# A change to a kernel

A Trainium2 kernel in raw Bass. Each change is traced through the code before it is run; then its result is given, and at the end why.

## The inputs

From the reference program:

~~~python
kernel_name = 'mk_hybrid_d1_jaxref_r8_b96e72'
~~~

The reference program's inputs, by name, type and shape:

~~~text
L0_attn_a_input_data: float32 [16, 256, 128]
L0_attn_a_qk: float32 [128, 128]
L0_attn_a_ov: float32 [128, 128]
L0_attn_b_ln1_g: float32 [128]
L0_attn_b_ln1_b: float32 [128]
L0_attn_b_w_in: float32 [128, 512]
L0_attn_b_w_conv: float32 [256, 4]
L0_attn_b_b_conv: float32 [256]
L0_attn_b_w_xproj: float32 [256, 96]
L0_attn_b_w_dt: float32 [64, 256]
L0_attn_b_b_dt: float32 [256]
L0_attn_b_A_log: float32 [256, 16]
L0_attn_b_Dp: float32 [256]
L0_attn_b_w_out: float32 [256, 128]
L0_attn_b_ln2_g: float32 [128]
L0_attn_b_ln2_b: float32 [128]
L0_attn_b_w_ff1: float32 [128, 512]
L0_attn_b_b_ff1: float32 [512]
L0_attn_b_w_ff2: float32 [512, 128]
L0_attn_b_b_ff2: float32 [128]
L0_ffn_Wg: float32 [128, 8]
L0_ffn_W1: float32 [8, 128, 256]
L0_ffn_W2: float32 [8, 256, 128]
~~~

## The kernel

This version passes the check below. Parts that the changes do not touch are left out, as marked.

~~~python
from contextlib import ExitStack
import concourse.bass as bass
from concourse import mybir
P = 128
ALU = mybir.AluOpType
ACT = mybir.ActivationFunctionType
AX = mybir.AxisListType.X
F32 = mybir.dt.float32
BF16 = mybir.dt.bfloat16
I32 = mybir.dt.int32
EPS = 1e-5
MASKED = -1e30
TOP_BIT = 29
class Chain:
    def __init__(self, eng, sem):
        self.eng, self.sem = eng, sem
        self.base, self.i, self.per, self.trips, self.k = 0, None, 0, 0, 0
    def loop(self, i, per, trips):
        self.base += self.k
        self.i, self.per, self.trips, self.k = i, per, trips, 0
# ... lines 21 to 24 left out
    def step(self, ins):
        ins.then_inc(self.sem, 1)
        self.k += 1
    def wait(self):
        at = self.base + self.k
        self.eng.wait_ge(self.sem, at if self.i is None else self.i * self.per + at)
    def link(self, ins):
        self.step(ins)
        self.wait()
def hybrid_kernel(nc, x_in, qk, ov, ln1_g, ln1_b, w_in, w_conv, b_conv, w_xproj, w_dt, b_dt, A_log, Dp, w_out,
                  ln2_g, ln2_b, w_ff1, b_ff1, w_ff2, b_ff2, Wg, W1, W2, out, routed_in, routed_out):
    B, S, D = x_in.shape
    T = B * S
    NT = T // P
    E = Wg.shape[1]
    F = W1.shape[2]
    FC = F // P
    CAP = max(1, T // E)
    RT = (T + E * (P - 1)) // P
    DI, TAPS = w_conv.shape
    NB = DI // P
    N = A_log.shape[1]
    R = w_dt.shape[0]
    FF = w_ff1.shape[1]
    FFC = FF // P
    G = 512
    NG = T // G
    GT = G // P
    GB = G // S
    PAD = TAPS - 1
    SP_ = S + PAD
    BC3 = 3 * 2 * N
    assert NT * E == 256 and RT % 3 == 0 and BC3 == 96 and S == 2 * P
    with ExitStack() as ctx:
        def sb(name, shape, dt=F32):
            return ctx.enter_context(nc.sbuf_tensor(name, shape, dt))
        def sem(name):
            return ctx.enter_context(nc.semaphore(name))
        bank = [ctx.enter_context(nc.psum_tensor(f"bank{k}", [P, 512], F32)) for k in range(4)]
        decay_ps = ctx.enter_context(nc.psum_tensor("decay_ps", [P, 2, NB, G], F32))
        bank += [decay_ps[:, s, b, :] for s in range(2) for b in range(NB)]
        bank = [b[:, :] for b in bank]
        X = sb("X", [P, NT, D])
# ... lines 68 to 71 left out
        delta, du, xm, zs = r_delta, r_du, r_xm, r_zs
        W1s = r_du[:, 0, 0:E * F].rearrange("p (e f) -> p e f", e=E)
# ... lines 74 to 76 left out
        XA = r_delta[:, 0, :].rearrange("p (j d) -> p j d", j=NT)
# ... lines 78 to 84 left out
        def carve(at, *shape):
            n = 1
            for k in shape:
                n *= k
            names = " ".join("abcd"[:len(shape)])
            v = work[:, at:at + n]
            if len(shape) > 1:
                v = v.rearrange(f"p ({names}) -> p {names}", **dict(zip("abcd", shape)))
            return v
        xn_a = carve(0, 2, 2, P)
        xT_a = carve(512, 2, S)
        uv_a = carve(1024, 2, 512)
        sc_a = carve(2048, 2, 384)
        pr_a = carve(2816, 2, 384)
        pT_a = carve(3584, 2, 384)
        xs = carve(0, 2, GT, P)
        xsT = carve(1024, 2, G)
        pe = carve(2048, E, NT)
        prob = carve(2304, E, NT)
        fA = carve(2560, E, NT)
        fB = carve(2816, E, NT)
        fC = carve(3072, E, NT)
        incl = carve(3328, E, NT)
        sel = carve(3584, E, NT)
        tl = carve(3840, NT)
        xin = carve(4096, 3, P)
        rxT = carve(4480, 3, P)
        rh = carve(0, 3, F)
# ... lines 113 to 123 stand in the diff
        C_bc = carve(5120, 2, G)
        hT = carve(2048, FFC, G)
        ygs = carve(2048, 2, NB, G)
        ident = sb("ident", [P, P])
        ones_b = sb("ones_b", [P, P], BF16)
        below_b = sb("below_b", [P, P], BF16)
        flag_b = sb("flag_b", [P, E, NT], BF16)
# ... lines 131 to 133 left out
        kk = sb("kk", [P, RT, E])
        etab = sb("etab", [P, RT], I32)
# ... lines 136 to 141 left out
        one_c = sb("one_c", [P, 1])
# ... lines 143 to 150 left out
        rs2 = sb("rs2", [P, NT])
        nmr2 = sb("nmr2", [P, NT])
# ... lines 153 to 156 left out
        g1, b1 = sb("g1", [P, 1]), sb("b1", [P, 1])
        g2, b2 = sb("g2", [P, 1]), sb("b2", [P, 1])
        win_s = sb("win_s", [P, 2 * DI])
        wfold = sb("wfold", [P, TAPS, DI])
        dBu = [dBu0, wfold[:, :, :].rearrange("p k c -> p (k c)").rearrange("p (b t) -> p b t", b=NB)]
        bconv_s = sb("bconv_s", [P, NB])
        wx_s = sb("wx_s", [P, NB, R + 2 * N])
        wbc3 = sb("wbc3", [P, NB, BC3])
        wdt_s = sb("wdt_s", [R, DI])
        bdt_s = sb("bdt_s", [P, NB])
# ... lines 167 to 176 left out
        bc_parts = sb("bc_parts", [BC3, T], BF16)
# ... lines 178 to 198 left out
        s_conv_ps = sem("s_conv_ps")
        class Turn:
            def __init__(self, tag):
                self.xs = sem(f"{tag}_xs")
                self.ps = sem(f"{tag}_ps")
                self.xT = sem(f"{tag}_xT")
        class Ffn:
            def __init__(self, l):
                self.turn = Turn(f"f{l}")
                self.copied = sem(f"f{l}_copied")
                self.logits = sem(f"f{l}_logits")
                self.shifted = sem(f"f{l}_shifted")
                self.exps = sem(f"f{l}_exps")
                self.flags = sem(f"f{l}_flags")
# ... lines 213 to 219 stand in the diff
                self.h = sem(f"f{l}_h")
                self.hT_ps = sem(f"f{l}_hT_ps")
# ... lines 222 to 234 stand in the diff
        m_bc = sem("m_bc")
        m_raw_ps = sem("m_raw_ps")
        m_raw = sem("m_raw")
        m_soft = sem("m_soft")
        m_delta = sem("m_delta")
        m_du = sem("m_du")
# ... lines 241 to 252 left out
        d_turn = Turn("d")
# ... lines 254 to 256 left out
        d_x = sem("d_x")
# ... lines 258 to 270 left out
        def apart(eng, semaphore, value):
            eng.wait_ge(semaphore, value)
            eng.sem_inc(s_passed, 1)
# ... lines 274 to 276 left out
        def _(sp):
            for q in range(4):
                a, b = q * NT // 4, (q + 1) * NT // 4
                sp.dma_start(X[:, a:b, :], x_tiles[:, a:b, :]).then_inc(s_x, 16)
            sp.dma_start(qk_s[:, :], qk).then_inc(s_attn_w, 16)
            sp.dma_start(ov_s[:, :], ov).then_inc(s_attn_w, 16)
            def experts(n):
                sp.dma_start(W1s, W1.rearrange("e d f -> d e f")).then_inc(s_experts[n], 16)
                for c in range(FC):
                    sp.dma_start(W2s[:, :, c, :], W2[:, c * P:(c + 1) * P, :].rearrange("e p d -> p e d")).then_inc(
                        s_experts[n], 16)
            experts(0)
            def ld(dst, src):
                sp.dma_start(dst, src).then_inc(s_weights, 16)
            with nc.allow_non_contiguous_dma(reason="small weights"):
                ld(Wg_s[:, :], Wg)
                for v, w in ((g1, ln1_g), (b1, ln1_b), (g2, ln2_g), (b2, ln2_b)):
# ... lines 294 to 296 left out
                ld(bconv_s[:, :], b_conv.rearrange("(b p) -> p b", p=P))
                ld(wx_s[:, :, :], w_xproj.rearrange("(b p) r -> p b r", p=P))
                ld(wdt_s[:, :], w_dt)
                ld(bdt_s[:, :], b_dt.rearrange("(b p) -> p b", p=P))
                ld(Aneg[:, :, :], A_log.rearrange("(b p) n -> p b n", p=P))
                ld(Dp_s[:, :], Dp.rearrange("(b p) -> p b", p=P))
                ld(wout_s[:, :, :], w_out.rearrange("(b p) d -> p b d", p=P))
                ld(wff1_s[:, :], w_ff1)
                ld(bff1_s[:, :], b_ff1.rearrange("(c p) -> p c", p=P))
                ld(wff2_s[:, :, :], w_ff2.rearrange("(c p) d -> p c d", p=P))
                ld(bff2_s[0:1, :], b_ff2.rearrange("(a d) -> a d", a=1))
            sp.wait_ge(s_zeros, 1)
# ... lines 309 to 333 stand in the diff
            routed_tiles(ffn[1])
            for q in range(4):
                a, b = q * NT // 4, (q + 1) * NT // 4
                sp.wait_ge(ffn[1].added, q + 1)
                sp.dma_start(out_tiles[:, a:b, :], X[:, a:b, :]).then_inc(s_out, 16)
            sp.wait_ge(s_out, 64)
        @block.gpsimd
        def _(pool):
            ch = Chain(pool, g_chain)
            pool.memset(Y[:, 0, :], 0.0).then_inc(s_zeros, 1)
            ch.step(pool.memset(ident[:, :], 0.0))
            ch.step(pool.memset(below_b[:, :], 1.0))
            ch.step(pool.memset(mask[:, :], 0.0))
            ch.step(pool.memset(resets[:, :, :], 1.0))
            ch.step(pool.memset(pick[:, :, :], 0.0))
            ch.step(pool.memset(ones_b[:, :], 1.0))
            ch.step(pool.memset(ones_row[:, :], 1.0))
            ch.step(pool.memset(one_c[:, :], 1.0))
            ch.step(pool.iota(em8[:, :, :], [[1, E], [0, NT]], base=-E, channel_multiplier=0,
# ... lines 353 to 355 left out
            ch.step(pool.affine_select(out=ident[:, :], in_=ident[:, :], compare_op=ALU.not_equal, fill=1.0, base=0,
                                       pattern=[[-1, P]], channel_multiplier=1))
            ch.step(pool.affine_select(out=below_b[:, :], in_=below_b[:, :], compare_op=ALU.is_gt, fill=0.0, base=0,
                                       pattern=[[1, P]], channel_multiplier=-1))
            ch.step(pool.affine_select(out=mask[:, P:S], in_=mask[:, P:S], compare_op=ALU.is_ge, fill=MASKED, base=0,
                                       pattern=[[-1, P]], channel_multiplier=1))
            ch.step(pool.memset(resets[:, :, 0:1], 0.0))
            for part in range(3):
                ch.link(pool.affine_select(out=pick[:, :, :], in_=pick[:, :, :], compare_op=ALU.not_equal, fill=1.0,
                                           base=-2 * N * part, pattern=[[-1, 2 * N], [0, P]], channel_multiplier=1))
            pool.sem_inc(s_const, 1)
            pool.sem_inc(c_hC, 2)
            def routed(f):
                pool.wait_ge(f.routed, 1)
                pool.wait_ge(s_routed_clear, 16)
                pool.wait_ge(f.copied, NG + 2)
                for j in range(NT):
# ... lines 373 to 389 stand in the diff
                    pool.wait_ge(c_h, g * N + (n + 3))
                    pool.wait_ge(c_C_sb, g * N + (n + 1))
                    pool.tensor_tensor(h[:, n % 4], h[:, n % 4], col(C_bc[:, s]).broadcast_to([P, NB, G]),
                                       ALU.mult).then_inc(c_hC, 1)
            routed(ffn[1])
        @block.scalar
        def _(act):
            ch = Chain(act, a_chain)
            A = nc.scalar.activation
            act.wait_ge(s_const, 1)
            act.preload_act_table(ACT.Exp)
            with act.Fori(0, B // 2) as i:
                for s in range(2):
                    act.wait_ge(a_uv_ps, i * 2 + (s + 1))
                    A(uv_a[:, s], bank[2 + s], ACT.Copy).then_inc(a_uv, 1)
                for s in range(2):
                    act.wait_ge(a_max, i * 4 + (2 * s + 2))
                    A(pr_a[:, s, 0:P], sc_a[:, s, 0:P], ACT.Exp, scale=-1.0, bias=nmax[:, s, 0:1],
                      accum_out=psum_e[:, s, 0:1])
                    A(pr_a[:, s, P:P + S], sc_a[:, s, P:P + S], ACT.Exp, scale=-1.0, bias=nmax[:, s, 1:2],
                      accum_out=psum_e[:, s, 1:2]).then_inc(a_exp, 1)
            def route_ffn(f):
                act.sem_inc(f.copied, 2)
                with act.Fori(0, NG // 2) as i:
                    for s in range(2):
                        apart(act, f.turn.xs, i * 2 + (s + 1))
                        A(XN[:, bass.ds(i * (2 * GT) + s * GT, GT), :], xs[:, s], ACT.Copy).then_inc(f.copied, 1)
                act.wait_ge(f.shifted, 1)
                A(pe, pe, ACT.Exp).then_inc(f.exps, 1)
                act.preload_act_table(ACT.Gelu)
# ... lines 420 to 447 stand in the diff
                for n in range(N):
                    s = n % 2
                    apart(act, c_h, g * N + (n + 1))
                    for b in range(NB):
                        d = delta[:, b, bass.ds(g * G, G)].rearrange("p (q t) -> p q t", q=GB)[:, :, 1:S]
                        o = decay_ps[:, s, b, :].rearrange("p (q t) -> p q t", q=GB)[:, :, 1:S]
                        last = A(o, d, ACT.Exp, scale=Aneg[:, b, n:n + 1])
                    last.then_inc(c_decay, 1)
                    act.wait_ge(c_C, g * N + (n + 1))
                    act.wait_ge(c_hC, g * N + (n + 1))
                    A(C_bc[:, s], bank[3], ACT.Copy).then_inc(c_C_sb, 1)
            with act.Fori(0, NG // 2) as i:
                for s in range(2):
                    if s == 0:
                        act.wait_ge(c_gated, NG + 1)
                    apart(act, p_xa, i * 2 + (s + 1))
                    A(ygs[:, s], xm[:, :, bass.ds(i * (2 * G) + s * G, G)], ACT.Copy).then_inc(p_yg, 1)
            act.preload_act_table(ACT.Gelu_apprx_tanh)
            with act.Fori(0, NG) as g:
                for c in range(FFC):
                    act.wait_ge(d_h_ps, g * FFC + (c + 1))
                    A(hT[:, c], bank[2 + c], ACT.Gelu_apprx_tanh, bias=bff1_s[:, c:c + 1]).then_inc(d_h, 1)
            route_ffn(ffn[1])
        @block.vector
        def _(dve):
# ... lines 473 to 495 left out
            def all_stats(tile):
# ... lines 497 to 502 left out
                ch.wait()
            def normed(dst, src, j, r, m):
                return V.tensor_scalar(dst, src[:, bass.ds(j, 1), :].rearrange("p a d -> p (a d)"),
                                       r[:, bass.ds(j, 1)], m[:, bass.ds(j, 1)], ALU.mult, ALU.add)
# ... lines 507 to 510 left out
            with dve.Fori(0, B // 2) as i:
# ... lines 512 to 515 left out
                for s in range(2):
                    dve.wait_ge(a_xT_ps, i * 2 + (s + 1))
                    V.tensor_copy(xT_a[:, s], bank[s][:, 0:S]).then_inc(a_xT, 1)
                for s in range(2):
                    apart(dve, a_sc_ps, i * 2 + (s + 1))
                    V.tensor_tensor_reduce(sc_a[:, s, 0:P], bank[4 + s][:, 0:P], mask[:, P:S], -1.0 / D ** 0.5,
                                           3e38, ALU.add, ALU.min, nmax[:, s, 0:1]).then_inc(a_max, 1)
                    V.tensor_tensor_reduce(sc_a[:, s, P:P + S], bank[4 + s][:, P:P + S], mask[:, :], -1.0 / D ** 0.5,
                                           3e38, ALU.add, ALU.min, nmax[:, s, 1:2]).then_inc(a_max, 1)
# ... lines 525 to 528 left out
                for s in range(2):
# ... lines 530 to 532 left out
                    for k in range(2):
                        xt = X[:, bass.ds(i * 4 + (2 * s + k), 1), :].rearrange("p a d -> p (a d)")
# ... lines 535 to 538 left out
            ch.wait()
            def turned(turn, src, r, m, done, copied=None):
                with dve.Fori(0, NG // 2) as i:
                    for s in range(2):
                        if copied is not None:
                            dve.wait_ge(copied, i * 2 + (s + 1))
                        for q in range(GT):
                            last = normed(xs[:, s, q, :], src, i * (2 * GT) + (s * GT + q), r, m)
                        last.then_inc(turn.xs, 1)
                    for s in range(2):
                        dve.wait_ge(turn.ps, i * 2 + (s + 1))
                        done(i, s).then_inc(turn.xT, 1)
            def route_ffn(f, last_layer):
# ... lines 552 to 555 left out
                dve.wait_ge(f.logits, 2 * (NG // 2))
                ch.link(V.tensor_reduce(tl, by_tile(logits), AX, ALU.max))
                V.tensor_tensor(pe, logits, over_experts(tl), ALU.subtract).then_inc(f.shifted, 1)
# ... lines 559 to 563 left out
                for k in range(TOP_BIT, -1, -1):
                    ch.link(V.tensor_tensor(flag_b[:, :, :], prob, over_tiles(cand[:, :].bitcast(F32)), ALU.is_ge))
                    with nc.allow_low_precision(reason="counts up to 32 are exact"):
                        V.tensor_reduce(cnt_b[:, :], flag_b[:, :, :], AX, ALU.add).then_inc(f.flags, 1)
# ... lines 568 to 575 left out
                with nc.allow_low_precision(reason="counts up to 32 are exact"):
                    V.tensor_reduce(cnt_b[:, :], above, AX, ALU.add).then_inc(f.flags, 1)
# ... lines 578 to 603 left out
                ch.link(V.tensor_tensor(fB, fB, em8[:, :, :], ALU.mult))
# ... lines 605 to 608 left out
                ch.link(V.tensor_scalar(e8i[:, :], incl[:, :, NT - 1], float(P - 1), None, ALU.add))
                ch.link(V.tensor_scalar(e8i[:, :], e8i[:, :], P.bit_length() - 1, None, ALU.logical_shift_right))
                ch.step(V.memset(e8[:, 2], 1.0))
                ch.link(V.tensor_copy(e8[:, 1], e8i[:, :]))
                ch.link(V.tensor_tensor_scan(e8[:, 3], e8[:, 2], e8[:, 1], 0.0, ALU.mult, ALU.add))
                ch.link(V.tensor_tensor(e8[:, 4], e8[:, 3], e8[:, 1], ALU.subtract))
                ch.link(V.tensor_scalar(e8[:, 5], e8[:, 4], float(P), None, ALU.mult))
                ch.link(V.tensor_tensor(fC, fC, over_tiles(e8[:, 5]), ALU.add))
                ch.link(V.tensor_tensor(fC, fC, fA, ALU.mult))
                ch.link(V.tensor_reduce(pos_f[:, :], by_tile(fC), AX, ALU.add))
                ch.link(V.tensor_tensor(kcmp[:, :, :], col(e8[:, 3]).broadcast_to([P, RT, E]), kk[:, :, :], ALU.is_le))
# ... lines 620 to 636 stand in the diff
                        xt = X[:, bass.ds(j, 1), :].rearrange("p a d -> p (a d)")
                        last = V.scalar_tensor_tensor(out=xt, in0=Y[:, bass.ds(j, 1), :].rearrange("p a d -> p (a d)"),
                                                      scalar=gate[:, bass.ds(j, 1)], in1=xt, op0=ALU.mult,
                                                      op1=ALU.add)
                        ch.loop(j - q * (NT // 4), 1, NT // 4)
                        ch.step(last)
                    ch.end()
                    ch.wait()
                    V.memset(t32[:, 0:1], 0.0).then_inc(f.added, 1)
            route_ffn(ffn[0], False)
            all_stats(X)
            norm_factors()
            ch.link(V.tensor_scalar(var4[:, :], var4[:, :], 0.25, None, ALU.mult))
            ch.link(V.tensor_tensor(var4[:, :], var4[:, :], rs[:, :], ALU.mult))
            ch.link(V.tensor_tensor(var4[:, :], var4[:, :], rs[:, :], ALU.mult))
            ch.link(V.tensor_scalar(vv[:, :], var4[:, :], 1.0, EPS, ALU.mult, ALU.add))
            rsqrt(vv, rs2)
            ch.link(V.tensor_tensor(rs2[:, :], rs2[:, :], rs[:, :], ALU.mult))
            ch.link(V.scalar_tensor_tensor(out=nmr2[:, :], in0=mean2[:, :], scalar=-0.5, in1=rs2[:, :],
                                           op0=ALU.mult, op1=ALU.mult))
            dve.wait_ge(s_weights, 16 * (N_WEIGHTS - 1))
            for k in range(TAPS):
                if k % 2 == 0:
                    dve.wait_ge(s_conv_ps, k // 2 + 1)
                V.tensor_tensor(wfold[:, k, :], win_s[:, 0:DI], bank[6 + k // 2][:, (k % 2) * DI:(k % 2 + 1) * DI],
                                ALU.mult).then_inc(s_weights_prep, 1)
            for b in range(NB):
                for c in range(3):
                    V.tensor_copy(wbc3[:, b, c * 2 * N:(c + 1) * 2 * N], wx_s[:, b, R:R + 2 * N]).then_inc(
                        s_weights_prep, 1)
# ... lines 667 to 697 stand in the diff
            dve.wait_ge(c_h, 1)
            dve.sem_inc(c_h, 1)
            dve.sem_inc(c_dBu, 1)
            dve.sem_inc(c_gated, 1)
            dve.wait_ge(m_du, NG)
            def times_B(g, n):
                m = g * N + n
                dve.wait_ge(c_h, m + 1)
                dve.wait_ge(c_B, m + 1)
                V.tensor_tensor(dBu[n % 2], du[:, :, tokens_of(g, n)], col(bank[2]).broadcast_to([P, NB, G]),
                                ALU.mult).then_inc(c_dBu, 1)
            def scan(g, n):
                m = g * N + n
# ... lines 711 to 713 left out
                V.tensor_tensor_scan(h[:, n % 4].rearrange("p b t -> p (b t)"),
                                     decay_ps[:, n % 2].rearrange("p b t -> p (b t)"),
                                     dBu[n % 2].rearrange("p b t -> p (b t)"), 0.0, ALU.mult, ALU.add).then_inc(c_h, 1)
            def gated(g):
                dve.wait_ge(c_y, g * N + (N + 4))
                at = tokens_of(g, 0)
# ... lines 720 to 731 left out
            for n in range(2, N):
                if n + 1 < N:
                    times_B(NG - 1, n + 1)
                scan(NG - 1, n)
            gated(NG - 1)
            with dve.Fori(0, NG // 2) as i:
                ch.loop(i, 2 * GT, NG // 2)
                for s in range(2):
                    for q in range(GT):
                        j = i * (2 * GT) + (s * GT + q)
                        ch.step(normed(XA[:, bass.ds(j, 1), :].rearrange("p a d -> p (a d)"), X, j, rs, nmr))
                    ch.wait()
                    dve.wait_ge(p_out_ps, i * 2 + (s + 1))
                    xa = XA[:, bass.ds(i * (2 * GT) + s * GT, GT), :]
                    V.tensor_tensor(xa, xa, bank[s].rearrange("p (q d) -> p q d", q=GT), ALU.add).then_inc(p_xa, 1)
            ch.end()
# ... lines 748 to 767 stand in the diff
            mm, tr = nc.tensor.matmul, nc.tensor.transpose
            pe_.wait_ge(s_const, 1)
            pe_.wait_ge(s_attn_w, 32)
            with pe_.Fori(0, B // 2) as i:
                for s in range(2):
                    pe_.wait_ge(a_xn, i * 2 + (s + 1))
                    for k in range(2):
                        last = tr(bank[s][:, k * P:(k + 1) * P], xn_a[:, s, k, :], ident[:, :])
                    last.then_inc(a_xT_ps, 1)
                for s in range(2):
                    pe_.wait_ge(a_xT, i * 2 + (s + 1))
                    mm(bank[2 + s][:, 0:S], qk_s[:, :], xT_a[:, s], start=True, stop=True)
                    for k in range(2):
                        last = mm(bank[2 + s][:, S + k * P:S + (k + 1) * P], xT_a[:, s, k * P:(k + 1) * P],
# ... lines 782 to 801 left out
            def turned(turn, then):
                with pe_.Fori(0, NG // 2) as i:
                    for s in range(2):
                        pe_.wait_ge(turn.xs, i * 2 + (s + 1))
                        for q in range(GT):
                            last = tr(bank[s][:, q * P:(q + 1) * P], xs[:, s, q, :], ident[:, :])
                        last.then_inc(turn.ps, 1)
                    for s in range(2):
                        pe_.wait_ge(turn.xT, i * 2 + (s + 1))
                        then(i, s)
            def route_ffn(f, n):
                def logits(i, s):
                    for q in range(GT):
                        j = i * (2 * GT) + (s * GT + q)
                        o = bank[2][:, 0:E * NT].rearrange("p (e j) -> p e j", e=E)[:, :, bass.ds(j, 1)]
                        last = mm(o.rearrange("p e a -> p (e a)"), xsT[:, s, q * P:(q + 1) * P], Wg_s[:, :],
                                  start=True, stop=True)
                    last.then_inc(f.logits, 1)
                turned(f.turn, logits)
                def count():
                    return mm(bank[3][:, 0:E], ones_b[:, :], cnt_b[:, :], start=True, stop=True)
                for k in range(TOP_BIT + 2):
                    pe_.wait_ge(f.flags, k + 1)
                    count().then_inc(f.counts, 1)
                flags = flag_b[:, :, :].rearrange("p e j -> p (e j)")
                for n_flags in (32, 33):
                    pe_.wait_ge(f.flags, n_flags)
                    mm(bank[0][:, 0:E * NT], below_b[:, :], flags, start=True, stop=True)
# ... lines 830 to 858 stand in the diff
                          start=True, stop=True)
# ... lines 860 to 893 stand in the diff
                mm(bank[2], pick[:, n % N, :], bc_parts[:, tokens_of(g, n)], start=True, stop=True).then_inc(c_B, 1)
            def pick_C(g, n):
                if n > 0:
                    pe_.wait_ge(c_C_sb, g * N + n)
                mm(bank[3], pick[:, N + n % N, :], bc_parts[:, tokens_of(g, n)], start=True, stop=True).then_inc(
                    c_C, 1)
            def sum_state(g, n):
                if n == 0:
                    pe_.wait_ge(c_gated, g + 1)
                    for b in range(NB):
                        mm(bank[b], diagD[:, b, :], xm[:, b, tokens_of(g, 0)], start=True, stop=False)
                pe_.wait_ge(c_hC, g * N + (n + 3))
                for b in range(NB):
                    last = mm(bank[b], ident[:, :], h[:, n % 4, b, :], start=False, stop=(n == N - 1))
# ... lines 908 to 914 left out
            with pe_.Fori(0, NG - 1) as g:
                for n in range(2, N + 2):
# ... lines 917 to 919 left out
            for n in range(2, N + 2):
                sum_state(NG - 1, n - 2)
                if n + 2 < N:
                    pick_B(NG - 1, n + 2)
                if n + 1 < N:
                    pick_C(NG - 1, n + 1)
            for s in range(2):
                pe_.sem_inc(p_xa, 1)
            with pe_.Fori(0, NG // 2) as i:
                for s in range(2):
                    pe_.wait_ge(p_yg, i * 2 + (s + 1))
                    for q in range(GT):
                        for b in range(NB):
# ... lines 933 to 954 stand in the diff
        "L0_attn_b_b_dt", "L0_attn_b_A_log", "L0_attn_b_Dp", "L0_attn_b_w_out", "L0_attn_b_ln2_g",
        "L0_attn_b_ln2_b", "L0_attn_b_w_ff1", "L0_attn_b_b_ff1", "L0_attn_b_w_ff2", "L0_attn_b_b_ff2",
        "L0_ffn_Wg", "L0_ffn_W1", "L0_ffn_W2"]
def kernel(**inputs):
    import numpy as _np
    import concourse.bacc as _bacc
# ... lines 961 to 970 left out
    rows = (tokens + experts * (P - 1)) // P * P
    args.append(nc.dram_tensor("out_0", shape, _mybir.dt.float32, kind="ExternalOutput").ap())
    for name in ("routed_in", "routed_out"):
        args.append(nc.dram_tensor(name, (rows, shape[2]), _mybir.dt.float32, kind="Internal").ap())
# ... lines 975 to 977 left out
~~~

## The check

Each version is built for the chip and then run in the instruction-level simulator with its race detector on. The run must end, and the outputs must be finite and agree with the reference within bounds. A version can fail by a data race, a semaphore race, a deadlock, NaN or inf, wrong values, a read of memory that it has not written, or a refusal by the build. The simulator fills memory that was never written with NaN and refuses most reads of bytes that still belong to an earlier tile.

## Change 1, to the kernel above

~~~diff
--- before.py
+++ after.py
@@ -113,11 +113,10 @@
         rhT = carve(768, 3, F)
         ry = carve(1536, 3, P)
         dtT = carve(0, 2, G)
-        bcr = carve(1024, 2, G)
-        sx = carve(2048, NB, G)
-        ab = carve(3072, NB, G)
-        ex = carve(4096, NB, G)
-        bc_hi = carve(5120, G // 2).bitcast(BF16)[0:BC3]
+        bcr = carve(1024, 1, G)
+        bc_hi = carve(1536, G // 2).bitcast(BF16)[0:BC3]
+        pos_part = carve(1792, 2, NB, G)
+        ln_part = carve(3840, 2, NB, G)
         xaT = carve(2048, B, SP_)
         h = carve(0, 4, NB, G)
         dBu0 = carve(4096, NB, G)
@@ -213,7 +212,7 @@
                 self.counts = sem(f"f{l}_counts")
                 self.routed = sem(f"f{l}_routed")
                 self.scattered = sem(f"f{l}_scattered")
-                self.loaded = [sem(f"f{l}_loaded{s}") for s in range(3)]
+                self.loaded = sem(f"f{l}_loaded")
                 self.x_ps = sem(f"f{l}_x_ps")
                 self.x = sem(f"f{l}_x")
                 self.h_ps = sem(f"f{l}_h_ps")
@@ -222,13 +221,15 @@
                 self.hT = sem(f"f{l}_hT")
                 self.y_ps = sem(f"f{l}_y_ps")
                 self.y = sem(f"f{l}_y")
-                self.stored = [sem(f"f{l}_stored{s}") for s in range(3)]
+                self.stored = sem(f"f{l}_stored")
                 self.gathered = [sem(f"f{l}_gathered{q}") for q in range(4)]
                 self.added = sem(f"f{l}_added")
         ffn = [Ffn(0), Ffn(1)]
         m_turn = Turn("m")
         m_xc_ps = sem("m_xc_ps")
-        m_silu = sem("m_silu")
+        m_xc = sem("m_xc")
+        m_z_ps = sem("m_z_ps")
+        m_z = sem("m_z")
         m_dt_ps = sem("m_dt_ps")
         m_dt = sem("m_dt")
         m_bc_ps = sem("m_bc_ps")
@@ -309,25 +310,21 @@
             sp.dma_start(routed_in.rearrange("(k p) d -> p k d", p=P),
                          col(Y[:, 0, :]).broadcast_to([P, RT, D])).then_inc(s_routed_clear, 16)
             def routed_tiles(f):
-                def load(i, s):
-                    sp.wait_ge(f.x_ps, i * 3 + (s + 1))
-                    sp.dma_start(xin[:, s, :], routed_in[bass.ds(i * (3 * P) + s * P, P), :]).then_inc(
-                        f.loaded[s], 16)
-                def store(i, s):
-                    sp.wait_ge(f.y, i * 3 + (s + 1))
-                    sp.dma_start(routed_out[bass.ds(i * (3 * P) + s * P, P), :], ry[:, s, :]).then_inc(
-                        f.stored[s], 16)
+                def rows(r, i):
+                    return r[bass.ds(i * (3 * P), 3 * P), :].rearrange("(k p) d -> p k d", p=P)
+                def load(i):
+                    sp.dma_start(xin, rows(routed_in, i)).then_inc(f.loaded, 16)
+                def store(i):
+                    sp.wait_ge(f.y, i + 2)
+                    sp.dma_start(rows(routed_out, i), ry).then_inc(f.stored, 16)
                 sp.wait_ge(f.scattered, 16 * NT)
-                for s in range(3):
-                    sp.sem_inc(f.stored[s], 16)
-                    load(0, s)
+                sp.sem_inc(f.stored, 16)
+                load(0)
                 with sp.Fori(0, RT // 3 - 1) as i:
-                    for s in range(3):
-                        load(i + 1, s)
-                    for s in range(3):
-                        store(i, s)
-                for s in range(3):
-                    store(RT // 3 - 1, s)
+                    sp.wait_ge(f.x_ps, i + 1)
+                    load(i + 1)
+                    store(i)
+                store(RT // 3 - 1)
             routed_tiles(ffn[0])
             sp.wait_ge(c_gated, NG + 1)
             experts(1)
@@ -373,17 +370,19 @@
                     pool.indirect_dma_start(out=routed_in, out_offset=bass.IndirectOffsetOnAxis(
                         ap=pos[:, j:j + 1], axis=0), in_=XN[:, j, :], in_offset=None,
                         bounds_check=RT * P - 1).then_inc(f.scattered, 16)
-                for s in range(3):
-                    pool.wait_ge(f.stored[s], 16 * (RT // 3 + 1))
+                pool.wait_ge(f.stored, 16 * (RT // 3 + 1))
                 for j in range(NT):
                     pool.indirect_dma_start(out=Y[:, j, :], out_offset=None, in_=routed_out,
                                             in_offset=bass.IndirectOffsetOnAxis(ap=pos[:, j:j + 1], axis=0),
                                             bounds_check=RT * P - 1).then_inc(f.gathered[j * 4 // NT], 16)
             routed(ffn[0])
-            with pool.Fori(0, NG) as g:
-                pool.wait_ge(m_delta, g + 1)
-                pool.tensor_tensor(du[:, :, bass.ds(g * G, G)], delta[:, :, bass.ds(g * G, G)],
-                                   xm[:, :, bass.ds(g * G, G)], ALU.mult).then_inc(m_du, 1)
+            with pool.Fori(0, NG // 2) as i:
+                for s in range(2):
+                    at = bass.ds(i * (2 * G) + s * G, G)
+                    pool.wait_ge(m_soft, i * 2 + (s + 1))
+                    pool.tensor_tensor(delta[:, :, at], pos_part[:, s], ln_part[:, s], ALU.add).then_inc(m_delta, 1)
+                    pool.wait_ge(m_delta, i * 2 + (s + 3))
+                    pool.tensor_tensor(du[:, :, at], delta[:, :, at], xm[:, :, at], ALU.mult).then_inc(m_du, 1)
             with pool.Fori(0, NG) as g:
                 for n in range(N):
                     s = n % 2
@@ -420,28 +419,37 @@
                 with act.Fori(0, RT // 3) as i:
                     for s in range(3):
                         act.wait_ge(f.h_ps, i * 3 + (s + 1))
-                        A(rh[:, s], bank[3 + s][:, 0:F], ACT.Gelu).then_inc(f.h, 1)
+                        A(rh[:, s], bank[s][:, 0:F], ACT.Gelu).then_inc(f.h, 1)
             route_ffn(ffn[0])
             act.wait_ge(s_weights, 16 * (N_WEIGHTS - 1))
             ch.link(A(Aneg[:, :, :], Aneg[:, :, :], ACT.Exp))
             ch.link(A(Aneg[:, :, :], Aneg[:, :, :], ACT.Copy, scale=-1.0))
             act.preload_act_table(ACT.Silu)
+            with act.Fori(0, NG) as g:
+                at = bass.ds(g * G, G)
+                apart(act, m_xc_ps, g + 1)
+                for b in range(NB):
+                    last = A(xm[:, b, at], bank[2 + b], ACT.Silu, bias=bconv_s[:, b:b + 1])
+                last.then_inc(m_xc, 1)
+                apart(act, m_z_ps, g + 1)
+                for b in range(NB):
+                    last = A(zs[:, b, at], bank[4 + b], ACT.Silu)
+                last.then_inc(m_z, 1)
+            act.preload_act_table_set("natural_log_exp_and_others")
+            act.sem_inc(m_delta, 2)
             with act.Fori(0, NG // 2) as i:
-                for s in range(2):
-                    at = bass.ds(i * (2 * G) + s * G, G)
-                    apart(act, m_xc_ps, i * 2 + (s + 1))
+                ch.loop(i, 2 * (NB + 1), NG // 2)
+                for s in range(2):
+                    apart(act, m_delta, i * 2 + (s + 1))
+                    act.wait_ge(m_raw_ps, i * 2 + (s + 1))
                     for b in range(NB):
-                        A(xm[:, b, at], bank[2 + b], ACT.Silu, bias=bconv_s[:, b:b + 1])
+                        ch.step(A(ln_part[:, s, b], bank[4 + 2 * s + b], ACT.Abs, bias=bdt_s[:, b:b + 1]))
                     for b in range(NB):
-                        last = A(zs[:, b, at], bank[4 + b], ACT.Silu)
-                    last.then_inc(m_silu, 1)
-            act.preload_act_table_set("natural_log_exp_and_others")
-            with act.Fori(0, NG) as g:
-                ch.loop(g, 2, NG)
-                act.wait_ge(m_raw, g + 1)
-                ch.link(A(ab, sx, ACT.Abs))
-                ch.link(A(ex, ab, ACT.Exp, scale=-1.0))
-                A(ab, ex, ACT.Ln, bias=one_c[:, 0:1]).then_inc(m_soft, 1)
+                        last = A(pos_part[:, s, b], bank[4 + 2 * s + b], ACT.Relu, bias=bdt_s[:, b:b + 1])
+                    last.then_inc(m_raw, 1)
+                    ch.wait()
+                    ch.link(A(ln_part[:, s], ln_part[:, s], ACT.Exp, scale=-1.0))
+                    A(ln_part[:, s], ln_part[:, s], ACT.Ln, bias=one_c[:, 0:1]).then_inc(m_soft, 1)
             ch.end()
             act.wait_ge(m_du, NG)
             with act.Fori(0, NG) as g:
@@ -620,17 +628,22 @@
                 ch.link(V.tensor_reduce(ktab[:, :], kcmp[:, :, :], AX, ALU.add))
                 ch.link(V.tensor_scalar(etab[:, :], ktab[:, :], float(E - 1), None, ALU.min))
                 V.tensor_copy(pos[:, :], pos_f[:, :]).then_inc(f.routed, 1)
-                with dve.Fori(0, RT // 3) as i:
-                    for s in range(3):
-                        dve.wait_ge(f.x_ps, i * 3 + (s + 4))
-                        V.tensor_copy(rxT[:, s], bank[s][:, 0:P]).then_inc(f.x, 1)
+                def turned_tiles(i):
+                    dve.wait_ge(f.x_ps, i + 1)
+                    V.tensor_copy(rxT, bank[6][:, 0:3 * P].rearrange("p (s t) -> p s t", s=3)).then_inc(f.x, 1)
+                def tiles(i, more):
+                    if more:
+                        turned_tiles(i + 1)
                     for s in range(3):
                         dve.wait_ge(f.hT_ps, i * 3 + (s + 1))
-                        V.tensor_copy(rhT[:, s], bank[s][:, 0:F]).then_inc(f.hT, 1)
-                    for s in range(3):
-                        dve.wait_ge(f.y_ps, i * 3 + (s + 1))
-                        dve.wait_ge(f.stored[s], i * 16 + 16)
-                        V.tensor_copy(ry[:, s], bank[3 + s][:, 0:P]).then_inc(f.y, 1)
+                        V.tensor_copy(rhT[:, s], bank[3 + s][:, 0:F]).then_inc(f.hT, 1)
+                    dve.wait_ge(f.stored, i * 16 + 16)
+                    dve.wait_ge(f.y_ps, i + 1)
+                    V.tensor_copy(ry, bank[7][:, 0:3 * P].rearrange("p (s d) -> p s d", s=3)).then_inc(f.y, 1)
+                turned_tiles(0)
+                with dve.Fori(0, RT // 3 - 1) as i:
+                    tiles(i, True)
+                tiles(RT // 3 - 1, False)
                 for q in range(4):
                     dve.wait_ge(f.gathered[q], 16 * NT // 4)
                     with dve.Fori(q * NT // 4, (q + 1) * NT // 4) as j:
@@ -667,31 +680,31 @@
                 V.tensor_scalar(diagD[:, b, :], ident[:, :], Dp_s[:, b:b + 1], None, ALU.mult).then_inc(
                     s_weights_prep, 1)
             ch.link(V.memset(xaT[:, :, 0:PAD], 0.0))
-            def into_xaT(i, s):
-                return V.tensor_scalar(xaT[:, bass.ds(i * (2 * GB) + s * GB, GB), PAD:SP_],
-                                       bank[s].rearrange("p (q t) -> p q t", q=GB), g1[:, 0:1], b1[:, 0:1],
-                                       ALU.mult, ALU.add)
-            turned(m_turn, X, rs2, nmr2, into_xaT)
+            def normed_group(g):
+                for q in range(GT):
+                    last = normed(xs[:, 0, q, :], X, g * GT + q, rs2, nmr2)
+                last.then_inc(m_turn.xs, 1)
+                dve.wait_ge(m_turn.ps, g + 1)
+                V.tensor_scalar(xaT[:, bass.ds(g * GB, GB), PAD:SP_], bank[0].rearrange("p (q t) -> p q t", q=GB),
+                                g1[:, 0:1], b1[:, 0:1], ALU.mult, ALU.add).then_inc(m_turn.xT, 1)
             with dve.Fori(0, NG) as g:
-                dve.wait_ge(m_dt_ps, g + 1)
-                V.tensor_copy(dtT[0:R, 0], bank[0][0:R, :]).then_inc(m_dt, 1)
-                dve.wait_ge(m_bc_ps, g + 1)
-                at = bass.ds(g * G, G)
-                ch.loop(g, 6, NG)
-                ch.link(V.tensor_copy(bc_hi[:, :], bank[1][0:BC3, :]))
-                ch.step(V.tensor_copy(bc_parts[0:2 * N, at], bc_hi[0:2 * N, :]))
-                ch.link(V.tensor_tensor(bcr[0:BC3, 0], bank[1][0:BC3, :], bc_hi[:, :], ALU.subtract))
-                ch.link(V.tensor_copy(bc_hi[:, :], bcr[0:BC3, 0]))
-                ch.step(V.tensor_copy(bc_parts[2 * N:4 * N, at], bc_hi[2 * N:4 * N, :]))
-                ch.link(V.tensor_tensor(bcr[0:BC3, 1], bcr[0:BC3, 0], bc_hi[:, :], ALU.subtract))
-                V.tensor_copy(bc_parts[4 * N:6 * N, at], bcr[4 * N:6 * N, 1]).then_inc(m_bc, 1)
-                dve.wait_ge(m_raw_ps, g + 1)
-                for b in range(NB):
-                    last = V.tensor_scalar(sx[:, b], bank[2 + b], bdt_s[:, b:b + 1], None, ALU.add)
-                last.then_inc(m_raw, 1)
-                dve.wait_ge(m_soft, g + 1)
-                V.scalar_tensor_tensor(out=delta[:, :, at], in0=sx, scalar=0.0, in1=ab, op0=ALU.max,
-                                       op1=ALU.add).then_inc(m_delta, 1)
+                normed_group(g)
+            with dve.Fori(0, NG // 2) as i:
+                ch.loop(i, 2 * 6, NG // 2)
+                for s in range(2):
+                    dve.wait_ge(m_dt_ps, i * 2 + (s + 1))
+                    V.tensor_copy(dtT[0:R, s], bank[s][0:R, :]).then_inc(m_dt, 1)
+                    dve.wait_ge(m_bc_ps, i * 2 + (s + 1))
+                    at = bass.ds(i * (2 * G) + s * G, G)
+                    bc, rest = bank[2 + s][0:BC3, :], bcr[0:BC3, 0]
+                    ch.link(V.tensor_copy(bc_hi[:, :], bc))
+                    ch.step(V.tensor_copy(bc_parts[0:2 * N, at], bc_hi[0:2 * N, :]))
+                    ch.link(V.tensor_tensor(rest, bc, bc_hi[:, :], ALU.subtract))
+                    ch.link(V.tensor_copy(bc_hi[:, :], rest))
+                    ch.step(V.tensor_copy(bc_parts[2 * N:4 * N, at], bc_hi[2 * N:4 * N, :]))
+                    ch.link(V.tensor_tensor(rest, rest, bc_hi[:, :], ALU.subtract))
+                    V.tensor_copy(bc_parts[4 * N:6 * N, at], rest[4 * N:6 * N]).then_inc(m_bc, 1)
+                    dve.wait_ge(m_bc, i * 2 + (s + 3))
             ch.end()
             dve.wait_ge(m_soft, NG)
             V.memset(decay_ps[:, :, :, 0:G:S], 0.0).then_inc(c_h, 1)
@@ -748,20 +761,32 @@
             dve.wait_ge(p_xa, NG + 2)
             all_stats(XA)
             norm_factors()
-            with dve.Fori(0, NG) as g:
-                ch.loop(g, 1, NG)
+            def normed_group(g):
                 for q in range(GT):
                     last = normed(xs[:, 0, q, :], XA, g * GT + q, rs, nmr)
                 last.then_inc(d_turn.xs, 1)
+            def turned_group(g):
                 dve.wait_ge(d_turn.ps, g + 1)
                 V.tensor_scalar(xsT[:, 0], bank[0], g2[:, 0:1], b2[:, 0:1], ALU.mult, ALU.add).then_inc(
                     d_turn.xT, 1)
+            def dense_out(g, more):
+                if more:
+                    normed_group(g + 1)
                 xt, xa = X[:, bass.ds(g * GT, GT), :], XA[:, bass.ds(g * GT, GT), :]
-                ch.link(V.tensor_tensor(xt, xt, xa, ALU.add))
+                ch.step(V.tensor_tensor(xt, xt, xa, ALU.add))
+                if more:
+                    turned_group(g + 1)
+                ch.wait()
                 dve.wait_ge(d_y_ps, g + 1)
                 V.tensor_tensor(xt, xt, bank[1].rearrange("p (q d) -> p q d", q=GT), ALU.add).then_inc(d_x, 1)
+            normed_group(0)
+            turned_group(0)
+            with dve.Fori(0, NG - 1) as g:
+                ch.loop(g, 1, NG - 1)
+                dense_out(g, True)
             ch.end()
-            dve.wait_ge(d_x, NG)
+            dense_out(NG - 1, False)
+            dve.wait_ge(d_x, NG + 1)
             route_ffn(ffn[1], True)
         @block.tensor
         def _(pe_):
@@ -830,29 +855,39 @@
                     mm(bank[1][:, 0:E * NT], ones_b[:, :], flags, start=True, stop=True).then_inc(f.counts, 1)
                 pe_.wait_ge(f.routed, 1)
                 pe_.wait_ge(s_experts[n], 16 * (1 + FC))
-                pe_.sem_inc(f.x_ps, 3)
-                with pe_.Fori(0, RT // 3) as i:
+                pe_.sem_inc(f.y, 1)
+                def turned_tiles(i):
+                    pe_.wait_ge(f.loaded, i * 16 + 16)
                     for s in range(3):
-                        pe_.wait_ge(f.loaded[s], i * 16 + 16)
-                        tr(bank[s][:, 0:P], xin[:, s, :], ident[:, :]).then_inc(f.x_ps, 1)
+                        last = tr(bank[6][:, s * P:(s + 1) * P], xin[:, s, :], ident[:, :])
+                    last.then_inc(f.x_ps, 1)
+                def tiles(i, more):
                     who = [pe_.value_load(etab[0:1, bass.ds(i * 3 + s, 1)], min_val=0, max_val=E - 1)
                            for s in range(3)]
+                    pe_.wait_ge(f.x, i + 1)
                     for s in range(3):
-                        pe_.wait_ge(f.x, i * 3 + (s + 1))
-                        mm(bank[3 + s][:, 0:F], rxT[:, s], W1s[:, bass.ds(who[s], 1), :].rearrange("p a f -> p (a f)"),
+                        mm(bank[s][:, 0:F], rxT[:, s], W1s[:, bass.ds(who[s], 1), :].rearrange("p a f -> p (a f)"),
                            start=True, stop=True).then_inc(f.h_ps, 1)
+                    if more:
+                        turned_tiles(i + 1)
                     for s in range(3):
                         pe_.wait_ge(f.h, i * 3 + (s + 1))
                         for c in range(FC):
-                            last = tr(bank[s][:, c * P:(c + 1) * P], rh[:, s, c * P:(c + 1) * P], ident[:, :])
+                            last = tr(bank[3 + s][:, c * P:(c + 1) * P], rh[:, s, c * P:(c + 1) * P], ident[:, :])
                         last.then_inc(f.hT_ps, 1)
+                    pe_.wait_ge(f.y, i + 1)
                     for s in range(3):
                         pe_.wait_ge(f.hT, i * 3 + (s + 1))
                         for c in range(FC):
-                            last = mm(bank[3 + s][:, 0:P], rhT[:, s, c * P:(c + 1) * P],
+                            last = mm(bank[7][:, s * P:(s + 1) * P], rhT[:, s, c * P:(c + 1) * P],
                                       W2s[:, bass.ds(who[s], 1), c, :].rearrange("p a d -> p (a d)"),
                                       start=(c == 0), stop=(c == FC - 1))
-                        last.then_inc(f.y_ps, 1)
+                    last.then_inc(f.y_ps, 1)
+                turned_tiles(0)
+                with pe_.Fori(0, RT // 3 - 1) as i:
+                    tiles(i, True)
+                tiles(RT // 3 - 1, False)
+                pe_.wait_ge(f.y, RT // 3 + 1)
             route_ffn(ffn[0], 0)
             for k in range(TAPS):
                 last = mm(bank[6 + k // 2][:, (k % 2) * DI:(k % 2 + 1) * DI], ones_row[0:1, :], wconv_row[0:1, k, :],
@@ -860,34 +895,64 @@
                 if k % 2:
                     last.then_inc(s_conv_ps, 1)
             pe_.wait_ge(s_weights_prep, TAPS + NB * 4)
-            def in_proj(i, s):
-                seqs = bass.ds(i * (2 * GB) + s * GB, GB)
+            def turned_group(turn, g):
+                pe_.wait_ge(turn.xs, g + 1)
+                for q in range(GT):
+                    last = tr(bank[0][:, q * P:(q + 1) * P], xs[:, 0, q, :], ident[:, :])
+                last.then_inc(turn.ps, 1)
+            pe_.sem_inc(m_xc, 1)
+            pe_.sem_inc(m_z, 1)
+            def in_proj(g, more):
+                seqs = bass.ds(g * GB, GB)
+                pe_.wait_ge(m_turn.xT, g + 1)
+                pe_.wait_ge(m_xc, g + 1)
                 for b in range(NB):
                     for k in range(TAPS):
-                        mm(bank[2 + b], wfold[:, k, b * P:(b + 1) * P], xaT[:, seqs, k:k + S],
-                           start=(k == 0), stop=(k == TAPS - 1))
-                if s == 0:
-                    pass
+                        last = mm(bank[2 + b], wfold[:, k, b * P:(b + 1) * P], xaT[:, seqs, k:k + S],
+                                  start=(k == 0), stop=(k == TAPS - 1))
+                last.then_inc(m_xc_ps, 1)
+                if more:
+                    turned_group(m_turn, g + 1)
+                pe_.wait_ge(m_z, g + 1)
                 for b in range(NB):
                     last = mm(bank[4 + b], win_s[:, DI + b * P:DI + (b + 1) * P], xaT[:, seqs, PAD:SP_],
                               start=True, stop=True)
-                last.then_inc(m_xc_ps, 1)
-                pe_.wait_ge(m_silu, i * 2 + (s + 1))
-            turned(m_turn, in_proj)
-            with pe_.Fori(0, NG) as g:
-                at = bass.ds(g * G, G)
-                for b in range(NB):
-                    last = mm(bank[0][0:R, :], wx_s[:, b, 0:R], xm[:, b, at], start=(b == 0), stop=(b == NB - 1))
-                last.then_inc(m_dt_ps, 1)
-                for b in range(NB):
-                    last = mm(bank[1][0:BC3, :], wbc3[:, b, :], xm[:, b, at], start=(b == 0), stop=(b == NB - 1))
-                last.then_inc(m_bc_ps, 1)
-                pe_.wait_ge(m_dt, g + 1)
-                for b in range(NB):
-                    last = mm(bank[2 + b], wdt_s[:, b * P:(b + 1) * P], dtT[0:R, 0], start=True, stop=True)
-                last.then_inc(m_raw_ps, 1)
-                pe_.wait_ge(m_bc, g + 1)
-                pe_.wait_ge(m_raw, g + 1)
+                last.then_inc(m_z_ps, 1)
+            turned_group(m_turn, 0)
+            with pe_.Fori(0, NG - 1) as g:
+                in_proj(g, True)
+            in_proj(NG - 1, False)
+            pe_.wait_ge(m_xc, NG + 1)
+            pe_.wait_ge(m_z, NG + 1)
+            pe_.sem_inc(m_bc, 2)
+            pe_.sem_inc(m_raw, 2)
+            with pe_.Fori(0, NG // 2) as i:
+                def to_dt(s):
+                    at = bass.ds(i * (2 * G) + s * G, G)
+                    for b in range(NB):
+                        last = mm(bank[s][0:R, :], wx_s[:, b, 0:R], xm[:, b, at], start=(b == 0), stop=(b == NB - 1))
+                    last.then_inc(m_dt_ps, 1)
+                def to_bc(s):
+                    at = bass.ds(i * (2 * G) + s * G, G)
+                    pe_.wait_ge(m_bc, i * 2 + (s + 1))
+                    for b in range(NB):
+                        last = mm(bank[2 + s][0:BC3, :], wbc3[:, b, :], xm[:, b, at], start=(b == 0),
+                                  stop=(b == NB - 1))
+                    last.then_inc(m_bc_ps, 1)
+                def to_raw(s):
+                    pe_.wait_ge(m_dt, i * 2 + (s + 1))
+                    pe_.wait_ge(m_raw, i * 2 + (s + 1))
+                    for b in range(NB):
+                        last = mm(bank[4 + 2 * s + b], wdt_s[:, b * P:(b + 1) * P], dtT[0:R, s], start=True,
+                                  stop=True)
+                    last.then_inc(m_raw_ps, 1)
+                to_dt(0)
+                to_bc(0)
+                to_dt(1)
+                to_raw(0)
+                to_bc(1)
+                to_raw(1)
+            pe_.wait_ge(m_bc, NG + 2)
             pe_.sem_inc(c_y, 4)
             def pick_B(g, n):
                 pe_.wait_ge(c_dBu, g * N + (n + 1))
@@ -933,22 +998,26 @@
                             last = mm(bank[s][:, q * P:(q + 1) * P], ygs[:, s, b, q * P:(q + 1) * P], wout_s[:, b, :],
                                       start=(b == 0), stop=(b == NB - 1))
                     last.then_inc(p_out_ps, 1)
-            with pe_.Fori(0, NG) as g:
-                pe_.wait_ge(d_turn.xs, g + 1)
-                for q in range(GT):
-                    last = tr(bank[0][:, q * P:(q + 1) * P], xs[:, 0, q, :], ident[:, :])
-                last.then_inc(d_turn.ps, 1)
+            pe_.sem_inc(d_x, 1)
+            def dense(g, more):
                 pe_.wait_ge(d_turn.xT, g + 1)
                 for c in range(FFC):
                     mm(bank[2 + c], wff1_s[:, c * P:(c + 1) * P], xsT[:, 0], start=True,
                        stop=True).then_inc(d_h_ps, 1)
+                if more:
+                    turned_group(d_turn, g + 1)
                 pe_.wait_ge(d_h, g * FFC + FFC)
+                pe_.wait_ge(d_x, g + 1)
                 for q in range(GT):
                     mm(bank[1][:, q * P:(q + 1) * P], ones_row[0:1, :], bff2_s[0:1, :], start=True, stop=False)
                     for c in range(FFC):
                         last = mm(bank[1][:, q * P:(q + 1) * P], hT[:, c, q * P:(q + 1) * P], wff2_s[:, c, :],
                                   start=False, stop=(c == FFC - 1))
                 last.then_inc(d_y_ps, 1)
+            turned_group(d_turn, 0)
+            with pe_.Fori(0, NG - 1) as g:
+                dense(g, True)
+            dense(NG - 1, False)
             route_ffn(ffn[1], 1)
 _INS = ["L0_attn_a_input_data", "L0_attn_a_qk", "L0_attn_a_ov", "L0_attn_b_ln1_g", "L0_attn_b_ln1_b",
         "L0_attn_b_w_in", "L0_attn_b_w_conv", "L0_attn_b_b_conv", "L0_attn_b_w_xproj", "L0_attn_b_w_dt",
~~~

### Trace

1. Hunks in order:
 - Carves: `bcr` becomes `carve(1024, 1, G)`, `bc_hi` moves to 1536, `sx`/`ab`/`ex` go, `pos_part` and `ln_part` arrive.
 - Semaphores: `loaded` and `stored` become single; `m_silu` becomes `m_xc`, `m_z_ps`, `m_z`.
 - SP: one load and one store per three tiles.
 - Pool: new `stored` wait; Pool now makes `delta` and then `du`.
 - ACT: `rh` reads `bank[s]`; SiLU is split; softplus uses Abs, Relu, Exp, Ln.
 - DVE: `rxT`, `rhT`, `ry` come from banks 6, 3–5, 7; per-group norm; double-buffered B/C split; dense loop pipelined.
 - PE: the matching expert, in_proj, dt/bc/raw and dense loops.

2. Sizes. The 512-column banks 4 to 7 are `2 * NB`, and `wfold` reads banks 6 and 7, which gives NB=2, DI=256, TAPS=4. With `NT * E == 256`, "counts up to 32" and S=256: NT=32, E=8, T=4096, B=16, NG=8. RT=(4096+8*127)//128=39, so RT//3=13. `rhT` at 768 fits F=256, FC=2.

3. Carves. `dtT` is 0..1024, `bcr` 1024..1536, `bc_hi` 1536..1792 (256 words hold 512 bf16), `pos_part` 1792..3840, `ln_part` 3840..5888. These are disjoint. `xaT` is 2048..2048+16*259=6192, so the new names add no extent. They do overlap `xaT`: can ACT write them while PE still reads `xaT`? ACT first waits `m_raw_ps` ≥ 1, which PE raises after every in_proj matmul, and matmuls complete in program order. Closed.

4. Expert loads. Could two DMAs be in flight on `f.loaded`? `load(0)` raises it to 16. `load(i+1)` waits `f.x_ps` ≥ i+1, raised by PE only after `f.loaded` ≥ 16i+16. At i=0, 16 is full before load(1) issues; at i=11, load(12) follows loaded=192. One at a time, and `xin` is overwritten only after its transposes finished. The Trainium skill's DMA page warns that two DMAs sharing a semaphore can meet a wait early; that case does not arise here. The views `[P,3,D]` match on both sides.

5. Stores. `f.stored` starts at 16 by `sp.sem_inc`. DVE waits 16i+16 before `ry`. For i=1 it needs 32, store(0) complete; store(1) needs `f.y` ≥ 3, hence that second copy. Only one store is in flight. The total is 16+13*16=224, and Pool waits 16*14=224.

6. `f.y`: PE adds 1 before `turned_tiles(0)`; DVE adds 13. Could DVE's increments stand in for PE's? DVE's first follows `y_ps`, raised by PE after its `sem_inc`, so no. SP's i+2 is i+1 copies. PE's i+1 before writing bank 7 is i copies: 1 at i=0, 2 at i=1, 13 at i=12. The final wait of 14 is reachable and frees bank 7 for the convolution broadcast.

7. Expert banks. Bank 6: `turned_tiles(i+1)` follows PE's `f.x` ≥ i+1, so the old copy has been read. `rxT` is rewritten after `x_ps` ≥ i+2, behind the h matmuls of i in PE order. Banks 0–2: PE waits every `f.h` of i before the h matmuls of i+1. Banks 3–5: every `f.hT` of i is waited before the next transposes. `rh` is rewritten after the next `h_ps`, behind the transposes; `rhT` after DVE's own `y_ps` wait. In bank 7 the three groups run one after another; per the Trainium skill's PSUM page, a `first_mm` clears bits and not data, so finished columns stand.

8. Does this loop deadlock? PE trip i waits `loaded` for i+1 after the h matmuls. SP issues that load after `x_ps` i+1, and before it only store(i-1), whose `f.y` i+1 comes from work PE already issued. DVE's first act in `tiles(i)` is `x_ps` i+2, raised before PE waits on `hT`. Nothing circular. The tail uses i=12: `x_ps` reaches 13, `f.x` 13, `hT` 39.

9. Routing banks: 3 held counts, 0 and 1 the prefix sums. PE waits `f.routed`, DVE's last routing op, before the new writes. `etab` precedes it too, so the earlier `value_load` is ordered.

10. in_proj. DVE writes `xs[:, 0]`, raises `xs`, waits `ps` g+1, then writes `xaT` and raises `xT`. PE transposes g+1 into bank 0 only after `xT` ≥ g+1. `m_xc` starts at 1; waiting g+1 means group g-1 was read from banks 2 and 3; `m_z` likewise for 4 and 5. At g=7 there is no lookahead, and NG+1=9 is reached for both.

11. dt/bc/raw. The removed waits at the loop's end need replacements. `to_bc(s)` waits `m_bc` ≥ 2i+s+1, meaning 2i+s-1 groups finished, so bank 2+s is free: trip 0 wants 1 and 2 and finds 2; trip 1 wants 3. `to_raw(s)` has the same arithmetic on `m_raw`, raised by the last Relu after both Abs. `to_dt(s)` rewrites bank s after the previous trip's `to_raw(s)` waited `m_dt`. `dtT[s]` is rewritten after a `m_dt_ps` that follows the old raw matmuls. Order dt0, bc0, dt1, raw0, bc1, raw1 against DVE's dt0, bc0, dt1, bc1 has no cycle.

12. DVE chain: link, step, link, link, step, link is 6 per group, 12 per trip, matching `ch.loop(i, 2 * 6, ...)`. The in-place `rest` subtract is same-address. The closing wait `m_bc` ≥ 2i+s+3 counts 2 plus this group, protecting single-buffered `bcr` and `bc_hi`.

13. ACT softplus: two Abs steps plus one linked Exp is 3, 6 per trip, matching `2 * (NB + 1)`. `ch.wait()` covers both Abs before Exp; the link covers Exp before Ln. Relu precedes Ln on a strict FIFO, so `m_soft` covers `pos_part`. Reuse: `m_delta` ≥ 2i+s+1 with base 2 means group 2i+s-2 was consumed by Pool. Relu(x)+ln(1+exp(-|x|)) is the old formula; the skill lists relu and abs as filler in every table set.

14. Pool: operands are SBUF only, `[P,2,512]` each. It waits `m_delta` ≥ 2i+s+3 before reading `delta`: 3 after its first add. ACT's +2 precedes through `m_soft`. Scan consumers keep `m_du` ≥ NG, and DVE's `decay_ps` memset keeps `m_soft` ≥ NG, after all reads of banks 4–7. PE's `m_bc` ≥ 10 equals the total and frees banks 2 and 3.

15. Dense. `normed_group(g+1)` rewrites `xs` after DVE waited `ps` g+1. `xsT` is rewritten after `ps` g+2, behind PE's ff1 of g. Bank 1 is guarded by `d_x` ≥ g+1 with base 1: at g=1, 2 means group 0 added. `hT` of g+1 waits on ff1 matmuls issued after ff2 of g. `ch.loop(g, 1, NG-1)` has one step; the tail steps after `ch.end()`, whose body is not printed. DVE's final wait 9 equals 1+8.

16. Weighing: no wait lacks its increment, and no reuse lacks an order. The riskiest access is the single-buffered `ry`/`xin` pair under shared semaphores, closed by `dve.wait_ge(f.stored, i * 16 + 16)` and `sp.wait_ge(f.x_ps, i + 1)`. The forecast is that the version should pass; the residual risk lies in unprinted lines.

Verdict before the run: it passes the check (chance of passing: 87 in 100).

### Result

The version passed the check.

## Why change 1 passed

A near version failed with a data race:

~~~text
PsumBankConflict: PSUM bank conflict (core 0): DVE READ(decay_ps) and the earlier PE WRITE(decay_ps) both use PSUM bank 7, partitions 0-31, and nothing orders them: the earlier instruction is PE instruction #545 and engine DVE is only synchronized with PE instructions through #541.
Prior Instruction I-4702 :  PE Matmult out=[dt.float32@decay_ps_set+1792:[[2048, 128], [1, 256]]] in=[dt.float32@r_delta_set+5376:[[8192, 1], [1, 256]], dt.float32@ones_row_set:[[128, 1], [1, 128]]] start_tensor_calc=True stop_tensor_calc=True tile_size=(32, 128) tile_position=(0, 0)  update:S[s_conv_ps]++1
[cut]
~~~

From that version to this one:

~~~diff
--- before.py
+++ after.py
@@ -888,4 +888,5 @@
                     tiles(i, True)
                 tiles(RT // 3 - 1, False)
+                pe_.wait_ge(f.y, RT // 3 + 1)
             route_ffn(ffn[0], 0)
             for k in range(TAPS):
~~~

The weakest place is the end of the expert loop on PE. The change moves the y product to `bank[7]`, which DVE reads in `V.tensor_copy(ry, bank[7][:, 0:3 * P]...)`. Bank 7 is `decay_ps[:, 1, 1, :]`. After `route_ffn(ffn[0], 0)` PE goes straight on to the convolution broadcast, which writes `bank[6 + k // 2]`; for k = 2 and 3 that is bank 7 again.

Inside the loop, `pe_.wait_ge(f.y, i + 1)` frees bank 7 only for the next trip. After the last trip no such wait remains, so the last `ry` copy needs `pe_.wait_ge(f.y, RT // 3 + 1)`. The count is 1 from PE's `sem_inc` plus 13 copies, 14, so all copies must be done.

The near version lacks exactly that line. Its message names a PE matmul into `decay_ps_set+1792` (1024 + 512 + 256: bank 7, second half, k = 3) that updates `s_conv_ps`, and a DVE read of bank 7 that nothing orders against it. The read's own instruction is cut, but it is the last `ry` copy: that is the only DVE read of bank 7 that the added wait newly orders before the broadcast, and with the wait the version passes.

The rule comes from the message and from the Trainium skill's PSUM page: two engines must not access one bank and quadrant unordered. In the kernel before the change, y was in `bank[3 + s]`, which the broadcast does not touch.

On a chip. No chip run of this version is shown, and a pass in the simulator leaves that open.

The trace in hindsight. Step 6 decided it: "The final wait of 14 is reachable and frees bank 7 for the convolution broadcast" is the line the near version lacks, and 1 + 13 = 14 holds. Step 16 names another place, `ry`/`xin`, as riskiest; that access is indeed closed by the lines quoted. Step 15's tail rested on the unprinted body of `ch.end()`; the pass settles it for the simulator.

To carry over. When a change moves a loop's PSUM output to another bank, look past the loop's last trip for the next writer of that bank on the producing engine, and check for a wait on the final reader's count.
